# A change to a kernel

A Trainium2 kernel in Tile. Each change is traced through the code before it is run; then its result is given, and at the end why.

## The kernel

This version passes the check below. Parts that the changes do not touch are left out, as marked.

~~~python
from contextlib import ExitStack
import concourse.bass as bass
import concourse.tile as tile
from concourse import mybir
from concourse._compat import with_exitstack
F32 = mybir.dt.float32
I32 = mybir.dt.int32
AF = mybir.ActivationFunctionType
OP = mybir.AluOpType
AX = mybir.AxisListType
P = 128
D = 128
H = 2
C = D // H
MSG = 64
TD = 32
ED = TD + MSG
GT = 4
GE = GT * P
# ... lines 20 to 34 left out
T = 8
CE = T * P
NN = P // H
NQ = 4
GN = NN // NQ
GH = P // NQ
QE = CE // NQ
NC = 104
NG = NQ * NC
EW = ED + 1
BITS = 8
# ... lines 46 to 51 stand in the diff
ROOT = D ** -0.5
LN_EXP = 6
SQRT = 3
# ... lines 55 to 61 stand in the diff
    NB = -(-N // P)
    NP = NB * P
    NF = N // P
    NR = N - NF * P
    EP = next(p for p in range(P, 0, -1) if E % p == 0)
    EC = E // EP
    G = E // GE + NB
    const = ctx.enter_context(tc.tile_pool(name="const", bufs=1))
    dram = ctx.enter_context(tc.tile_pool(name="dram", bufs=1, space=bass.MemoryType.DRAM))
# ... lines 71 to 80 left out
    ident = const.tile([P, P], F32, name="ident")
    nc.vector.tensor_scalar(ident, jp, 0.0, None, op0=OP.is_equal)
    before = const.tile([P, P], F32, name="before")
    nc.vector.tensor_scalar(before, jp, 0.0, None, op0=OP.is_gt)
# ... lines 85 to 92 left out
        nc.sync.dma_start(t, bass.AP(tensor=ap.tensor, offset=ap.offset, ap=[[0, P], [1, n]]))
# ... lines 94 to 98 left out
    order = ctx.enter_context(ExitStack())
    op = order.enter_context(tc.tile_pool(name="order", bufs=1))
    dsti = op.tile([EP, EC], I32, name="dsti")
    nc.sync.dma_start(dsti, dst.rearrange("(p j) -> p j", j=EC))
    srci = op.tile([EP, EC], I32, name="srci")
# ... lines 104 to 110 stand in the diff
    nc.sync.dma_start(xall[:, :NF, :], x[:NF * P, :].rearrange("(b p) d -> p b d", p=P))
    nv = const.tile([P, NB], F32, name="nv")
    nc.vector.memset(nv, 0.0)
    nc.sync.dma_start(nv[:, :NF], node_vec[:NF * P].rearrange("(b p) -> p b", p=P))
    if NR:
        nc.sync.dma_start(nv[:NR, NF:NF + 1], node_vec[NF * P:N].rearrange("(p a) -> p a", a=1))
    wt = {}
    for c, w in ((1, conv1), (2, conv2)):
# ... lines 119 to 130 left out
        nc.vector.tensor_scalar(bqs, bq, 1.0 / C ** 0.5, None, op0=OP.mult)
        wt[c] = (wq, bqs, wkvs, bkvs, we)
    tw = bcast("tw", time_w, TD)
    tb = bcast("tb", time_b, TD)
    bng = column("bng", bn_g)
    bnb = column("bnb", bn_b)
# ... lines 137 to 143 stand in the diff
        nc.scalar.dma_start(flat[:, s:s + n], zeros[:, :n])
    hi_i = op.tile([EP, EC], I32, name="hi_i")
    nc.vector.tensor_scalar(hi_i, dsti, 7, None, op0=OP.arith_shift_right)
    lo_i = op.tile([EP, EC], I32, name="lo_i")
    nc.vector.tensor_scalar(lo_i, dsti, P - 1, None, op0=OP.bitwise_and)
    hi = op.tile([EP, EC], F32, name="hi")
    nc.vector.tensor_copy(hi, hi_i)
    lo1 = op.tile([EP, EC], F32, name="lo1")
    nc.vector.tensor_scalar(lo1, lo_i, 1.0, None, op0=OP.add)
    srcf = op.tile([EP, EC], F32, name="srcf")
    nc.vector.tensor_copy(srcf, srci)
    with tc.tile_pool(name="ow", bufs=2) as ow, tc.tile_pool(name="ops", bufs=1, space=bass.MemoryType.PSUM) as ops:
        per = op.tile([EP, NB], F32, name="per")
        for b in range(NB):
            oh = ow.tile([EP, EC], F32, name="oh")
# ... lines 159 to 181 left out
        rows = const.tile([P, G], I32, name="rows")
        nc.vector.tensor_scalar(rows, blk, float(P), row, op0=OP.mult, op1=OP.add)
# ... lines 184 to 186 left out
        fresh = const.tile([P, G], F32, name="fresh")
# ... lines 188 to 190 left out
        for b in range(NB):
            oh = ow.tile([EP, EC], F32, name="oh")
            nc.vector.tensor_scalar(oh, hi, float(b), None, op0=OP.is_equal)
            run = ow.tile([EP, EC], F32, name="run")
            nc.vector.tensor_tensor_scan(run, ones[:EP, 0:1].to_broadcast([EP, EC]), oh, off[:, b:b + 1],
                                         OP.mult, OP.add)
            hit = ow.tile([EP, EC], F32, name="hit")
            nc.vector.tensor_mul(hit, run, oh)
# ... lines 199 to 205 stand in the diff
        pq = psum.tile([P, GE], F32, name="pq", tag="pq")
        nc.tensor.matmul(pq[:, :n * P], wq, hT, start=True, stop=True)
        qs = work.tile([P, 4, P], F32, name="qs", tag="qs")
# ... lines 209 to 211 left out
        kv = work.tile([P, 4, w], F32, name=f"kv{c}", tag="kv")
# ... lines 213 to 220 left out
    with tc.tile_pool(name="pw", bufs=2) as pw, tc.tile_pool(name="pps", bufs=2, space=bass.MemoryType.PSUM) as pps:
        for b0 in range(0, NB, 4):
# ... lines 223 to 231 left out
    with tc.tile_pool(name="rw", bufs=3) as rwp:
# ... lines 233 to 246 left out
    srcs = const.tile([P, G, GT], I32, name="srcs")
    dloc = const.tile([P, G, GT], F32, name="dloc")
    def encode(r, kv, work):
        def t3(name):
            return work.tile([P, GT, TD], F32, name=name)
        shape = [P, GT, TD]
# ... lines 253 to 265 left out
        nc.vector.tensor_scalar(h, z, COS[-1], None, op0=OP.mult)
        for a in COS[-2:0:-1]:
            nc.vector.scalar_tensor_tensor(h, h, a, z, op0=OP.add, op1=OP.mult)
        nc.scalar.activation(r[:, :, :TD], h, AF.Copy, bias=COS[0])
    def conv(c, kv_d, qt_d, agg_d):
        we = wt[c][4]
# ... lines 272 to 278 stand in the diff
            p_pt = cs.enter_context(tc.tile_pool(name=f"p_pt{c}", bufs=2, space=bass.MemoryType.PSUM))
            p_av = cs.enter_context(tc.tile_pool(name=f"p_av{c}", bufs=1, space=bass.MemoryType.PSUM))
# ... lines 281 to 286 left out
            def front(g):
# ... lines 288 to 297 left out
                nc.gpsimd.indirect_dma_start(out=qt, out_offset=None, in_=qt_d,
                                             in_offset=bass.IndirectOffsetOnAxis(ap=rowsg, axis=0))
                kv = load.tile([P, GT, w], F32, name="kv")
                for t in range(GT):
                    nc.gpsimd.indirect_dma_start(out=kv[:, t, :], out_offset=None, in_=kv_d,
                                                 in_offset=bass.IndirectOffsetOnAxis(ap=srcs[:, g, t:t + 1], axis=0))
# ... lines 304 to 327 left out
            def back(g, qt, kve, kt, mask):
# ... lines 329 to 337 left out
                mp = work.tile([P, H], F32, name="mp")
# ... lines 339 to 345 left out
                keep = work.tile([P, H], F32, name="keep")
# ... lines 347 to 350 left out
                for h in range(H):
                    nc.scalar.activation(s[:, h, :], s[:, h, :], AF.Exp, bias=neg[:, h:h + 1],
                                         accum_out=sums[:, h:h + 1])
                    pp = p_pt.tile([P, GT, P], F32, name="pp")
# ... lines 355 to 375 left out
                nc.gpsimd.indirect_dma_start(out=agg_d, out_offset=bass.IndirectOffsetOnAxis(ap=rowsg, axis=0),
                                             in_=res, in_offset=None)
# ... lines 378 to 381 left out
    conv(1, kv1_d, qt1_d, agg1_d)
    with ExitStack() as bs:
# ... lines 384 to 390 stand in the diff
            nc.sync.dma_start(a[:, :n], agg1_d[b0 * P:(b0 + n) * P, :].rearrange("(b p) d -> p b d", p=P))
            nc.vector.tensor_add(a[:, :n], a[:, :n], skip[:, b0:b0 + n])
            pt = pps.tile([P, GE], F32, name="pt")
            for i in range(n):
                nc.tensor.transpose(pt[:, i * P:(i + 1) * P], a[:, i, :], ident)
            nc.scalar.copy(hT[:, b0 * P:(b0 + n) * P], pt[:, :n * P])
        mu = one.tile([P, 1], F32, name="mu")
        nc.vector.tensor_reduce(mu, hT[:, :N], AX.X, OP.add)
        nc.vector.tensor_scalar(mu, mu, 1.0 / N, None, op0=OP.mult)
        nc.vector.tensor_scalar(hT, hT, mu, None, op0=OP.subtract)
# ... lines 401 to 409 left out
        for b0 in range(0, NB, 4):
# ... lines 411 to 415 left out
    with tc.tile_pool(name="ln", bufs=2) as ln:
        nb = 7
        for b0 in range(0, NB, nb):
            n = min(nb, NB - b0)
            shape = [P, n, D]
# ... lines 421 to 443 left out
def load_features(nc, pl, x, node_vec):
    N = x.shape[0]
    NF = N // P
    NR = N - NF * P
    rows = pl.rows = pl.hT[:, :NF * (1 + D)].rearrange("p (b d) -> p b d", d=1 + D)
    pl.cuts = list(zip(range(0, NF, 12), [*range(12, NF, 12), NF]))
    nc.sync.dma_start(pl.times, node_vec[:NF * P].rearrange("(p b) -> p b", b=NF))
    for i, (b0, b1) in enumerate(pl.cuts):
        nc.sync.dma_start(rows[:, b0:b1, 1:], x[:NF * P, :].rearrange("(p b) d -> p b d", b=NF)[:, b0:b1])
        if i == 0:
            nc.sync.dma_start(pl.rest[:NR, 1:], x[NF * P:N, :])
            nc.sync.dma_start(pl.rest[:NR, 0:1], node_vec[NF * P:N].rearrange("(p a) -> p a", a=1))
def pass_features(nc, pl, dram, N):
    NF = pl.rows.shape[1]
    pl.xv_d = dram.tile([N, 1 + D], F32, name="xv_d")
    to = pl.xv_d[:NF * P, :].rearrange("(p b) d -> p b d", b=NF)
    for i, (b0, b1) in enumerate(pl.cuts):
# ... lines 461 to 465 left out
def room(nc, pl, const, c, w, brief=None):
    wq, wk = ((brief or const).tile([P, D], F32, name=f"{name}{c}") for name in ("fwq", "fwk"))
    web, ws = (const.tile([P, D], F32, name=f"{name}{c}") for name in ("fwe", "fws"))
    bq, bk = (const.tile([P, 1], F32, name=f"{name}{c}") for name in ("fbq", "fbk"))
    nc.gpsimd.memset(web[ED:], 0.0)
    pl.raw[c] = (wq, wk, web, bq, bk)
    pl.web[c] = web
    pl.ws[c] = ws
    return ((wq, w["Wq"]), (wk, w["Wk"]), (web[:ED], w["We"]), (bq, w["bq"].rearrange("(p a) -> p a", a=1)),
            (bk, w["bk"].rearrange("(p a) -> p a", a=1)), (web[ED:EW], w["bv"].rearrange("(a d) -> a d", a=1)),
            (ws, w["Ws"]))
def load_column(eng, const, name, ap):
    t = const.tile([P, 1], F32, name=name)
    eng.dma_start(t, ap.rearrange("(p a) -> p a", a=1))
    return t
def broadcast(nc, const, name, ap, n):
    t = const.tile([P, n], F32, name=name)
    nc.sync.dma_start(t, bass.AP(tensor=ap.tensor, offset=ap.offset, ap=[[0, P], [1, n]]))
    return t
def load_others(nc, pl, const, conv2, bn_g, bn_b):
    for i, (to, ap) in enumerate(pl.later):
# ... lines 487 to 489 left out
    pl.bs2 = broadcast(nc, const, "fbs2", conv2["bs"], D)
    yield
    pl.bng = load_column(nc.sync, const, "fbng", bn_g)
    pl.bnb = load_column(nc.sync, const, "fbnb", bn_b)
    yield
def matrices(nc, pl, c, const, bank, brief=None):
    wq, wk, web, bq, bk = pl.raw[c]
    turned = []
    for i, w in enumerate((wq, wk, web)):
        pt = bank()
        nc.tensor.transpose(pt, w, pl.ident)
        t = (brief or const).tile([P, P], F32, name=f"ftr{c}{i}")
        if i < 2:
            nc.scalar.copy(t, pt)
        else:
            nc.vector.memset(t, 0.0)
            nc.vector.tensor_copy(t[:, :ED], pt[:, :ED])
            nc.vector.tensor_copy(t[:, ED:EW], bk)
        turned.append(t)
        yield
    wqt, wkt, wett = turned
    for i, kt in enumerate((wkt, wett)):
        for h in range(H):
            r = slice(h * C, (h + 1) * C)
            pm = bank()
            nc.tensor.matmul(pm, wqt[r, :], kt[r, :], start=True, stop=True)
            a = const.tile([P, P], F32, name=f"fm{c}{h}{i}")
            nc.scalar.activation(a, pm, AF.Copy, scale=-1.0 / C ** 0.5)
            pb = bank()
            nc.tensor.matmul(pb[:, 0:1], kt[r, :], bq[r, :], start=True, stop=True)
            b = const.tile([P, 1], F32, name=f"fb{c}{h}{i}")
            nc.vector.tensor_scalar(b, pb[:, 0:1], -1.0 / C ** 0.5, None, op0=OP.mult)
            pl.mats[c].append((a, b))
            yield
    if c == 0:
        pl.mats[c].append((pl.ws[0], pl.bs1))
def codes(nc, pl, const, mw, bank):
    cn = mw.tile([P, P], F32, name="fcn")
    nc.vector.memset(cn, 0.0)
    bits = mw.tile([P, BITS], I32, name="fnbits")
    nc.vector.tensor_tensor(bits, pl.lanes.to_broadcast([P, BITS]), pl.bitm, OP.bitwise_and)
    nc.vector.tensor_scalar(cn[:, ED:ED + BITS], bits, 0.0, APART, op0=OP.not_equal, op1=OP.mult)
# ... lines 532 to 539 stand in the diff
        pg = bank()
        pl.step = nc.tensor.matmul(pg, a, fT, start=True, stop=True)
        if i == 2 * H:
            skip = work.tile([P, GE], F32, name="fskip", tag="fskip", bufs=1)
            nc.scalar.activation(skip, pg, AF.Identity, bias=b)
            nc.scalar.dma_start(pl.skip_d[:, b0 * GE:(b0 + 1) * GE], skip)
        elif i < H:
            nc.scalar.activation(o[:, :, i, 0], pg, AF.Identity, bias=b)
        else:
            nc.vector.scalar_tensor_tensor(
                o[:, :, i - H, 1].rearrange("p (b n) -> p b n", n=P), pg.rearrange("p (b n) -> p b n", n=P), b,
                pl.code[:, None, :].to_broadcast([P, GE // P, P]), op0=OP.add, op1=OP.add)
# ... lines 552 to 573 stand in the diff
    N = x.shape[0]
    E = dst.shape[0]
    NP = pl.NP
    hT = pl.hT
    ident, wv, web, tw, tb = pl.ident, pl.wv, pl.web, pl.tw, pl.tb
    const = ctx.enter_context(tc.tile_pool(name="fconst", bufs=1))
    dram = ctx.enter_context(tc.tile_pool(name="fdram", bufs=1, space=bass.MemoryType.DRAM))
    h_d = dram.tile([N + NN, D], F32, name="h_d")
    hn_d = dram.tile([N, D], F32, name="hn_d")
    at_round = [0]
    stats = const.tile([P, -(-N // GE), 6], F32, name="fstats")
# ... lines 585 to 591 stand in the diff
        if k == NC - 1:
            return range(2 * g - 3, 2 * g + 1)
        return range(max(2 * g - 1, 0 if k == 0 else -1), 2 * g + 2 + (k == g == 0))
    whole = (E - (NC - 1) * CE) // P
    qpi = const.tile([P, 1], F32, name="qpi")
    nc.vector.memset(qpi, HALF_PI)
    eps = const.tile([NN, 1], F32, name="feps")
    nc.vector.memset(eps, EPS)
    place_of = pl.place_of
# ... lines 601 to 606 left out
    def targets():
        aside = pw.tile([P, GE // P, P], F32, name="fhr", bufs=2)
        none, spare, lane = aside[:, 0, :NC], aside[:, 1, :NC], aside[:, 2, :NQ]
        nc.vector.tensor_copy(lane[:, 0:1], pl.lanes)
        nc.vector.memset(lane[:, 1:2], 0.0)
        for i in range(1, NQ):
            nc.vector.tensor_scalar(lane[:, 2:3], lane[:, 0:1], GH * i - 0.5, -float(GH), op0=OP.is_gt, op1=OP.mult)
            nc.vector.tensor_add(lane[:, 1:2], lane[:, 1:2], lane[:, 2:3])
        nc.vector.tensor_add(lane[:, 3:4], lane[:, 0:1], lane[:, 1:2])
        own = lane[:, 3:4]
        nbq = pl.nbf[:, :NG].rearrange("a (c i) -> a c i", i=NQ)
        away = const.tile([1, 3, NQ, NC], F32, name="faway")
        for i in range(NQ):
            nc.vector.tensor_sub(away[:, 0, i], nbq[:, :, i], nbq[:, :, 0])
        nc.vector.tensor_sub(away[:, 1].rearrange("a i c -> a c i"), pl.nbf[:, 1:].rearrange("a (c i) -> a c i", i=NQ), nbq)
        nc.vector.tensor_scalar(away[:, 1], away[:, 1], 0.0, None, op0=OP.max)
        past = const.tile([1, NQ, NC], F32, name="fpast")
# ... lines 624 to 629 stand in the diff
                nc.tensor.matmul(pg[q * GH:(q + 1) * GH, i, :NC], pl.ones[0:1, :GH], away[:, i, q], start=True, stop=True)
        nc.vector.tensor_scalar(none, pg[:, 1, :NC], float(H), own, op0=OP.mult, op1=OP.is_le)
        nc.vector.tensor_scalar(target, pg[:, 0, :NC], float(H), own, op0=OP.mult, op1=OP.add)
        last = pl.bank()[:, :3]
        nc.tensor.matmul(last, pl.ones[0:1], pl.nbf[:, NQ * (NC - 4):NQ * (NC - 1):NQ], start=True, stop=True)
        own = aside[:, 2, NQ:NQ + 3]
        nc.vector.scalar_tensor_tensor(own, none[:, NC - 4:NC - 1], AWAY, target[:, NC - 4:NC - 1], op0=OP.mult, op1=OP.add)
        nc.vector.scalar_tensor_tensor(own, last, float(H), own, op0=OP.mult, op1=OP.add)
        for i in range(2):
            nc.vector.tensor_scalar(closing[:, i], own[:, i:i + 2], -float(H * base(NC - 3 + i)), None, op0=OP.add)
        nc.vector.tensor_scalar(spare, pg[:, 2, :NC], float(H), lane[:, 0:1], op0=OP.mult, op1=OP.add)
        nc.vector.tensor_sub(spare, spare, target)
        nc.vector.tensor_mul(spare, spare, none)
        nc.vector.tensor_add(target, target, spare)
    AHEAD = 4
# ... lines 645 to 649 left out
    def conv(c, extra, first_blocks=None):
        cs = ExitStack()
        load = cs.enter_context(tc.tile_pool(name=f"fload{c}", bufs=6 if c else AHEAD + 3))
        work = cs.enter_context(tc.tile_pool(name=f"fwork{c}", bufs=2))
        small = cs.enter_context(tc.tile_pool(name=f"fsmall{c}", bufs=3))
        p_tr = cs.enter_context(tc.tile_pool(name=f"fp_tr{c}", bufs=4, space=bass.MemoryType.PSUM))
        p_s = cs.enter_context(tc.tile_pool(name=f"fp_s{c}", bufs=2 if c else 1, space=bass.MemoryType.PSUM))
        p_a = cs.enter_context(tc.tile_pool(name=f"fp_a{c}", bufs=2, space=bass.MemoryType.PSUM))
        pl.bank = lambda: p_tr.tile([P, GE], F32, name="fpg", tag="tr")
# ... lines 659 to 664 left out
        ring = cs.enter_context(tc.tile_pool(name=f"fring{c}", bufs=1))
# ... lines 666 to 672 left out
        def send(n=1):
            for _ in range(min(n, len(outgoing))):
                to, rows = outgoing.pop(0)
# ... lines 676 to 678 left out
        def fetch(k):
            s = ch[k] = Plan()
            s.behind = ch.get(k - 1)
# ... lines 682 to 684 left out
            for j in range(NQ * k, NQ * k + NQ):
                lo, hi = bounds(j)
# ... lines 687 to 695 stand in the diff
            if c:
                nc.sync.dma_start(s.f[:, :T * EC], ea_d[k])
            elif k < NC - 1:
                nc.sync.dma_start(s.e[:, :, attr], edge_attr_64[k * CE:(k + 1) * CE, :].rearrange("(t p) d -> p t d", p=P))
            else:
                e0 = k * CE + whole * P
                nc.vector.memset(s.e[:, whole:], 0.0)
                nc.sync.dma_start(s.e[:, :whole, attr], edge_attr_64[k * CE:e0, :].rearrange("(t p) d -> p t d", p=P))
# ... lines 704 to 707 left out
            if c == 0:
                s.skip = load.tile([P, NN], F32, name="fsk", bufs=AHEAD + 4)
                nc.sync.dma_start(s.skip, pl.skip_d[:, s.to])
            if c:
# ... lines 712 to 714 left out
                nc.sync.dma_start(s.r, res_d[s.to, :])
                send()
        def mark(k):
            e = ch[k].e
            bits = small.tile([P, T, BITS], I32, name="fbits")
            nc.vector.tensor_tensor(bits, pl.dsts[:, :, k:k + 1].to_broadcast([P, T, BITS]),
                                    pl.bitm[:, None, :].to_broadcast([P, T, BITS]), OP.bitwise_and)
            nc.vector.tensor_scalar(e[:, :, ED:ED + BITS], bits, 0.0, None, op0=OP.is_equal)
# ... lines 723 to 728 stand in the diff
                row = nc.gpsimd.indirect_dma_start(
                    out=f[:, t, :D + 1 - c], out_offset=None, in_=(h_d[:N, :] if k < RAW else hn_d) if c else pl.xv_d,
                    in_offset=bass.IndirectOffsetOnAxis(ap=pl.srcs[:, t, k:k + 1], axis=0))
                if behind is not None:
                    tc.add_manual_dep(row.ins, behind.ins.name, together, reason="the row gathers of a chunk keep TensorE's pace")
                    behind = None
        shape = [P, T, TD]
        def lead(k):
            return 3 if c else AHEAD
        def yield_first(bring):
            if not c:
                bring(range(T))
                return
            bring(range(5))
            bring(range(5, T), pl.step)
            first_blocks()
# ... lines 745 to 751 stand in the diff
        def encode(k):
            s = ch[k]
            if not args:
                args.append(work.tile([P, 2, T, TD], F32, name="farg"))
            arg = args[0][:, len(args) - 1]
            args.append(k)
            rel = work.tile([P, T], F32, name="frel")
            nc.vector.tensor_sub(rel, s.x[:, :, 0], pl.ew[:, :, k])
# ... lines 760 to 779 left out
        def turn_rows(k, u):
# ... lines 781 to 785 left out
            px = p_tr.tile([P, GE], F32, name="fpx", tag="tr")
# ... lines 787 to 793 left out
        def turn_terms(k, u, copy=nc.scalar.copy):
# ... lines 795 to 804 left out
        def score(k, bank=None):
# ... lines 806 to 842 left out
            s.pt = work.tile([P, GE], F32, name="fpt")
# ... lines 844 to 850 left out
        def gather_sums(k, bank=None):
# ... lines 852 to 889 left out
        def finish_turn(k, copy=nc.vector.tensor_copy):
            s = ch[k]
            for i, r in enumerate((slice(P, 2 * P), slice(0, P))):
                if fixed(k):
                    nc.tensor.matmul(s.po[:, i], s.behind.a[:, r], s.sel[:, 0], start=True, stop=False)
                    step = nc.tensor.matmul(s.po[:, i], s.a[:, r], s.sel[:, 1], start=False, stop=True)
                else:
                    step = nc.tensor.transpose(s.po[:, i], s.a[:, r], s.sel[:, 0])
# ... lines 898 to 914 left out
        def complete(k):
# ... lines 916 to 929 left out
            nc.vector.scalar_tensor_tensor(res, po[:NN, 0], 1.0, s.r, op0=OP.mult, op1=OP.add, accum_out=mean)
            nc.vector.tensor_scalar(mean, mean, -1.0 / D, None, op0=OP.mult)
            off = small.tile([NN, 1], F32, name="foff")
            nc.vector.tensor_scalar(off, mean, ROOT, None, op0=OP.mult)
            var = small.tile([NN, 1], F32, name="fvar")
            sq = small.tile([NN, D], F32, name="fsq")
            nc.scalar.activation(sq, res, AF.Square, bias=off, scale=ROOT, accum_out=var)
            done.append((s.to, res, mean, var))
# ... lines 938 to 944 stand in the diff
            for _ in range(n):
                next(gen, None)
        with cs, tc.manual_schedule():
# ... lines 948 to 951 left out
            for k in range(-lead(-NC), NC - 2):
                def on(j):
                    return 0 <= j < NC
                coming = [j for j in range(k + lead(k - 1), k + lead(k) + 1) if on(j)]
# ... lines 956 to 962 stand in the diff
                    send()
                elif not coming:
# ... lines 965 to 967 left out
                elif k < -1 and c:
                    for t in range(0, T, 2):
# ... lines 970 to 979 left out
                step = turn_weights(k - 1) if on(k - 1) else None
# ... lines 981 to 992 left out
                if on(k - 2):
                    step = finish_turn(k - 2)
                if k >= -1 and not filling:
                    bring((3,), step)
                step = turn_in(k + 1, 0) if on(k + 1) else None
# ... lines 998 to 1001 left out
                step = turn_in(k + 1, 1) if on(k + 1) else None
# ... lines 1003 to 1116 left out
            for _ in extra:
                pass
            for rows in done:
                store(*rows)
# ... lines 1121 to 1128 stand in the diff
            rows = turned_rows(b0)
            nc.vector.bn_stats(stats[:, b0], hT[:, r0:r0 + n])
            yield
            put_rows(h_d, b0, *rows)
            yield
        def turned_rows(b0, rows=None):
            r0 = b0 * GE
            n = -(-min(GE, N - r0) // P)
            pt = pl.bank().rearrange("p (b d) -> p b d", d=P)
            for i in range(n):
                step = nc.tensor.transpose(pt[:, i], hT[:, r0 + i * P:r0 + (i + 1) * P], ident)
            if rows is None:
                rows = pw.tile([P, GE // P, P], F32, name="fhr", bufs=2)
            nc.vector.tensor_copy(rows[:, :n], pt[:, :n])
            return rows, step
        def put_rows(to, b0, rows, step):
            r0 = b0 * GE
            n = min(GE, N - r0)
            full = n // P
            if full:
                nc.sync.dma_start(to[r0:r0 + full * P, :].rearrange("(b p) d -> p b d", p=P), rows[:, :full])
            left = n - full * P
            for a, b in ((0, left // 16 * 16), (left // 16 * 16, left)):
                if a < b:
                    nc.sync.dma_start(to[r0 + full * P + a:r0 + full * P + b, :], rows[a:b, full])
            return step
        def put_last(r0, n):
# ... lines 1156 to 1163 left out
            if full < nb:
                nc.scalar.copy(rows[:n - full * P, full], pt[:n - full * P, full])
# ... lines 1166 to 1169 left out
        def rest():
            def second():
# ... lines 1172 to 1178 stand in the diff
                for _ in range(2):
                    next(others, None)
                    yield
            yield from others
            needs = [max(k for k in range(NC - 1) if bounds(NQ * k)[0] < (b0 + 1) * GE) for b0 in blocks[:-2]]
            for b0, k in enumerate(needs):
                while at_round[0] < 3 + k:
                    yield
# ... lines 1187 to 1190 left out
        with tc.manual_schedule():
# ... lines 1192 to 1234 left out
            with tc.tile_pool(name="fpp2", bufs=3, space=bass.MemoryType.PSUM) as pp, tc.manual_schedule():
                pl.bank = lambda: pp.tile([P, GE], F32, name="fpg")
# ... lines 1237 to 1241 left out
                pb = pp.tile([P, 2, P], F32, name="fpb", bufs=1)
# ... lines 1243 to 1253 left out
def tile_gnn_resnorm(ctx: ExitStack, tc: tile.TileContext, x, src, dst, edge_attr_64, edge_weight, node_vec,
                     time_w, time_b, conv1, conv2, bn_g, bn_b, out):
    nc = tc.nc
    N = x.shape[0]
    E = src.shape[0]
    keep = ctx.enter_context(tc.tile_pool(name="keep", bufs=1))
    made = ctx.enter_context(tc.tile_pool(name="made", bufs=1, space=bass.MemoryType.DRAM))
    nbs = keep.tile([1, NG], I32, name="nbs")
    oki = keep.tile([1, 1], I32, name="oki")
    got = Plan()
    with tc.tile_pool(name="plan", bufs=1) as pl, tc.tile_pool(name="planw", bufs=2) as mw, \
            tc.tile_pool(name="planp", bufs=2, space=bass.MemoryType.PSUM) as pp, tc.manual_schedule():
        left = E - (NC - 1) * CE
        NP = got.NP = -(-(N + NN) // GE) * GE
        got.hT = keep.tile([P, NP], F32, name="fhT")
        nc.gpsimd.memset(got.hT[:, N // P * (1 + D):], 0.0)
# ... lines 1270 to 1275 stand in the diff
        drows = pl.tile([NC, CE + 1], I32, name="drows")
        nc.gpsimd.memset(drows[96:, left:], PAD)
        srows = pl.tile([NC, CE], I32, name="srows")
        nc.gpsimd.memset(srows[96:, left:], 0)
        erows = pl.tile([NC, CE], F32, name="erows")
        nc.gpsimd.memset(erows[96:, left:], 0.0)
        def rows(eng, to, flat, n, parts=((0, 96), (96, NC - 1)), end=None):
            for r0, r1 in parts:
                eng.dma_start(to[r0:r1], bass.AP(tensor=flat.tensor, offset=flat.offset + r0 * CE, ap=[[CE, r1 - r0], [1, n]]))
            if end or end is None and len(parts) > 1:
                eng.dma_start(to[NC - 1:, :left], flat[(NC - 1) * CE:].rearrange("(a e) -> a e", a=1))
        for eng, r0, r1 in ((nc.sync, 0, 48), (nc.scalar, 48, 96), (nc.scalar, 96, NC - 1)):
# ... lines 1288 to 1301 stand in the diff
        nc.gpsimd.iota(jpp, pattern=[[1, P]], base=0, channel_multiplier=-1)
        lane_i = keep.tile([P, 1], I32, name="lane_i")
        nc.gpsimd.iota(lane_i, pattern=[[0, 1]], base=0, channel_multiplier=1)
        bitm = got.bitm = keep.tile([P, BITS], I32, name="fbitm")
        nc.gpsimd.memset(bitm[:, 0:1], PAD)
        for i in range(1, BITS):
            nc.gpsimd.memset(bitm[:, i:i + 1], 1 << (i - 1))
# ... lines 1309 to 1324 stand in the diff
        def columns(t, to):
            if t.dtype != F32:
                f = mw.tile([NC, CE], F32, name="rowf")
                nc.vector.tensor_copy(f, t[:, :CE])
                t = f
            for t0 in range(0, T, 4):
                pt = pp.tile([P, 4, NC], F32, name="fpx")
# ... lines 1332 to 1350 stand in the diff
        prior = pl.tile([1, NC, NQ], F32, name="prior")
        nc.vector.memset(prior[:, 0:1, 0:1], -1.0)
        nc.vector.tensor_copy(prior[:, :, 1:], py[:, :NQ - 1, :NC].rearrange("a i c -> a c i"))
        nc.vector.tensor_copy(prior[:, 1:, 0], py[:, NQ - 1, :NC - 1])
        at = starts.rearrange("a c i -> a (c i)")
        ahead = prior.rearrange("a c i -> a (c i)")
        nbf = got.nbf = keep.tile([1, NG + 1], F32, name="nbf")
        first = NG - NQ
        nc.vector.memset(nbf[:, 0:1], 0.0)
        nc.vector.tensor_tensor_scan(nbf[:, 1:first], most[:, 1:first], at[:, 1:first], 0.0, OP.add, OP.min)
# ... lines 1361 to 1372 stand in the diff
        nc.vector.tensor_scalar(edge[:, 2:3], ends[:, 0, 0:1], N - P + 0.5, None, op0=OP.is_lt)
        nc.vector.scalar_tensor_tensor(most[:, 0:NQ], ends[:, 0], 0.0, nbf[:, first:NG], op0=OP.add, op1=OP.is_ge,
                                       accum_out=edge[:, 3:4])
        nc.vector.scalar_tensor_tensor(most[:, 0:NQ - 1], ends[:, 1, :NQ - 1], 0.0, nbf[:, first + 1:NG], op0=OP.add,
                                       op1=OP.is_lt, accum_out=edge[:, 4:5])
        for i, (of, limit, op) in enumerate(((nbf[:, first - 1:first], N - NN - GN - 0.5, OP.is_lt),
                                             (nbf[:, first - NQ:first - NQ + 1], N - NN + 0.5, OP.is_gt),
                                             (nbf[:, first - 1:first], N - GN + 0.5, OP.is_gt),
                                             (at[:, first:first + 1], N - NN - 0.5, OP.is_lt),
# ... lines 1382 to 1417 stand in the diff
    got.nbs = nbs
    ok = nc.values_load(oki[0:1, 0:1], min_val=0, max_val=1)
# ... lines 1420 to 1426 stand in the diff
    import numpy as np
    import concourse.bacc as bacc
    nc = bacc.Bacc("TRN2", target_bir_lowering=False, num_devices=1)
    given, args = {}, {}
    for name, a in arrays.items():
        a = np.ascontiguousarray(a)
        given[f"in_{name}"] = a
        args[name] = nc.dram_tensor(f"in_{name}", a.shape, mybir.dt.from_np(a.dtype), kind="ExternalInput").ap()
# ... lines 1435 to 1445 left out
~~~

## The check

Each version is built for the chip and then run in the instruction-level simulator with its race detector on. The run must end, and the outputs must be finite and agree with the reference within bounds. A version can fail by a data race, a semaphore race, a deadlock, NaN or inf, wrong values, a read of memory that it has not written, or a refusal by the build. The simulator fills memory that was never written with NaN and refuses most reads of bytes that still belong to an earlier tile. Tile gives a tile its slot at its first write; tiles of one tag take their slots in the order in which the code first writes them, while other ready work may be reordered; a deadlock over slots is found when the kernel is built.

## Change 1, to the kernel above

~~~diff
--- before.py
+++ after.py
@@ -46,6 +46,8 @@
 PAD = 1 << 13
 EC = ED + 2 * BITS
 FW = 1 + D + EC
+RING = 7
+EARLY = 2
 APART = 2.0 ** 120
 AWAY = 2.0 ** 20
 HIGHEST = 2.0 ** 119
@@ -55,7 +57,7 @@
 SWITCH = NC - 3
 @with_exitstack
 def general(ctx: ExitStack, tc: tile.TileContext, x, src, dst, edge_attr_64, edge_weight, node_vec,
-            time_w, time_b, conv1, conv2, bn_g, bn_b, out):
+            time_w, time_b, conv1, conv2, bn_g, bn_b, out, room, columns):
     nc = tc.nc
     N = x.shape[0]
     E = src.shape[0]
@@ -104,7 +106,7 @@
     nc.sync.dma_start(srci, src.rearrange("(p j) -> p j", j=EC))
     ew = op.tile([EP, EC], F32, name="ew")
     nc.sync.dma_start(ew, edge_weight.rearrange("(p j) -> p j", j=EC))
-    xall = const.tile([P, NB, D], F32, name="xall")
+    xall, skip = (room[:, i * NB * D:(i + 1) * NB * D].rearrange("p (b d) -> p b d", d=D) for i in range(2))
     if NR:
         nc.vector.memset(xall[:, NF, :], 0.0)
         nc.sync.dma_start(xall[:NR, NF, :], x[NF * P:N, :])
@@ -137,7 +139,7 @@
     flat = rec_d.rearrange("(p r) d -> p (r d)", p=P)
     span = G * GE // P * RW
     step = RW * GT * (-(-64 // GT))
-    zeros = op.tile([P, step], F32, name="zeros")
+    zeros = columns[:, :step]
     nc.gpsimd.memset(zeros, 0.0)
     for s in range(0, span, step):
         n = min(step, span - s)
@@ -199,7 +201,6 @@
             nc.vector.tensor_add(posf, posf, hit)
         pos = op.tile([EP, EC], I32, name="pos")
         nc.vector.tensor_copy(pos, posf)
-    skip = const.tile([P, NB, D], F32, name="skip")
     def project(c, b0, n, hT, kv_d, qt_d, work, psum):
         wq, bqs, wkvs, bkvs, _ = wt[c]
         w = 2 * D + (c == 1)
@@ -272,7 +273,7 @@
         w = 2 * D + (c == 1)
         with ExitStack() as cs:
             load = cs.enter_context(tc.tile_pool(name=f"load{c}", bufs=3))
-            work = cs.enter_context(tc.tile_pool(name=f"work{c}", bufs=3))
+            work = cs.enter_context(tc.tile_pool(name=f"work{c}", bufs=2))
             state = cs.enter_context(tc.tile_pool(name=f"state{c}", bufs=2))
             p_tr = cs.enter_context(tc.tile_pool(name=f"p_tr{c}", bufs=3, space=bass.MemoryType.PSUM))
             p_s = cs.enter_context(tc.tile_pool(name=f"p_s{c}", bufs=2, space=bass.MemoryType.PSUM))
@@ -384,7 +385,7 @@
         one = bs.enter_context(tc.tile_pool(name="bn1", bufs=1))
         pw = bs.enter_context(tc.tile_pool(name="bnw", bufs=2))
         pps = bs.enter_context(tc.tile_pool(name="bnp", bufs=2, space=bass.MemoryType.PSUM))
-        hT = one.tile([P, NP], F32, name="hT")
+        hT = columns[:, :NP]
         for b0 in range(0, NB, 4):
             n = min(4, NB - b0)
             a = pw.tile([P, 4, D], F32, name="a")
@@ -532,8 +533,10 @@
     nc.vector.tensor_scalar(cn[:, ED + BITS:EC], bits, 0.0, APART, op0=OP.is_equal, op1=OP.mult)
     pt = bank()
     nc.tensor.transpose(pt, cn, pl.ident)
+    yield
     pl.code = const.tile([P, P], F32, name="fcode")
     nc.vector.tensor_copy(pl.code, pt)
+    yield
 def tables(nc, pl, c, fT, b0, work, bank):
     o = work.tile([P, GE, H, 2], F32, name="fo", tag="fo", bufs=1)
     for i, (a, b) in enumerate(pl.mats[c]):
@@ -552,22 +555,59 @@
         if i == 2 * H - 1:
             nc.scalar.dma_start(pl.tab_d[c][:, b0 * GE:(b0 + 1) * GE], o)
         yield
-def turn_features(nc, pl, mp, N):
+def turn_features(nc, pl, bank, N):
     xT = pl.xT
     NF = pl.rows.shape[1]
-    nc.vector.memset(xT[:, N:], 0.0)
     lanes = xT[:, :NF * P].rearrange("d (p b) -> d b p", b=NF)
     for b0 in range(0, NF, 4):
         n = min(4, NF - b0)
-        px = mp.tile([P, 4, P], F32, name="fpx")
+        px = bank().rearrange("p (i n) -> p i n", n=P)
         for i in range(n):
             nc.tensor.transpose(px[:, i], pl.rows[:, b0 + i, 1:], pl.ident)
-        eng = nc.scalar.copy if b0 // 4 % 2 else nc.vector.tensor_copy
-        eng(lanes[:, b0:b0 + n], px[:, :n])
+        nc.scalar.copy(lanes[:, b0:b0 + n], px[:, :n])
+        yield
     if N > NF * P:
-        px = mp.tile([P, 4, P], F32, name="fpx")
+        px = bank().rearrange("p (i n) -> p i n", n=P)
         nc.tensor.transpose(px[:, 0], pl.rest[:, 1:], pl.ident)
-        nc.vector.tensor_copy(xT[:, NF * P:N], px[:, 0, :N - NF * P])
+        nc.scalar.copy(xT[:, NF * P:N], px[:, 0, :N - NF * P])
+        yield
+def split_rows(pl, slot):
+    f = pl.ring[:, slot % RING]
+    return (f, f[:, :T * EC].rearrange("p (t d) -> p t d", d=EC),
+            f[:, T * EC:].rearrange("p (t d) -> p t d", d=1 + D))
+def pick_times(nc, pl, pool, bank, srows, node_vec):
+    N = node_vec.shape[0]
+    NA = -(-N // P)
+    hi_i = pool.tile([EARLY, CE], I32, name="fhi")
+    nc.vector.tensor_scalar(hi_i, srows[:EARLY], 7, None, op0=OP.arith_shift_right)
+    hi = pool.tile([EARLY, CE], F32, name="fhif")
+    nc.vector.tensor_copy(hi, hi_i)
+    lo_i = pool.tile([P, T, EARLY], I32, name="flo")
+    nc.vector.tensor_scalar(lo_i, pl.srcs[:, :, :EARLY], P - 1, None, op0=OP.bitwise_and)
+    lo = pool.tile([P, T, EARLY], F32, name="flof")
+    nc.vector.tensor_copy(lo, lo_i)
+    lane = pool.tile([P, 1], F32, name="flane")
+    nc.vector.tensor_copy(lane, pl.lanes)
+    one = pool.tile([EARLY, EARLY, NA], F32, name="fone")
+    nc.vector.tensor_copy(one, pl.ident[:EARLY, :EARLY, None].to_broadcast([EARLY, EARLY, NA]))
+    yield
+    for k in range(EARLY):
+        times = split_rows(pl, k)[2]
+        for u in range(T // 4):
+            pb = bank()
+            nc.tensor.matmul(pb[:NA], one[:, k], hi[:, u * GE:(u + 1) * GE], start=True, stop=True)
+            oh = pool.tile([NA, GE], F32, name="foh", bufs=2)
+            nc.vector.tensor_scalar(oh, pb[:NA], lane[:NA], None, op0=OP.is_equal)
+            yield
+            pc = bank().rearrange("p (i n) -> p i n", n=P)
+            for i in range(4):
+                nc.tensor.matmul(pc[:, i], oh[:, i * P:(i + 1) * P], pl.hours, start=True, stop=True)
+            for i in range(4):
+                t = u * 4 + i
+                junk = pool.tile([P, P], F32, name="fjunk", bufs=2)
+                nc.vector.scalar_tensor_tensor(junk, pl.place_of, lo[:, t, k:k + 1], pc[:, i], op0=OP.is_equal,
+                                               op1=OP.mult, accum_out=times[:, t, 0:1])
+            yield
 @with_exitstack
 def ordered(ctx: ExitStack, tc: tile.TileContext, pl, x, dst, edge_attr_64, conv2, bn_g, bn_b, out):
     nc = tc.nc
@@ -585,7 +625,7 @@
     res_d = dram.tile([NP, D], F32, name="res_d")
     ea_d = dram.tile([NC, P, T * EC], F32, name="ea_d")
     et_d = dram.tile([NC, EC, CE], F32, name="et_d")
-    xT = pl.xT = const.tile([P, NP], F32, name="fxT")
+    xT = pl.xT
     def bounds(j):
         return max(0, N - GN * (NG - j)), min(N - GN if j % NQ else N - NN, GN * j)
     def window(k, g):
@@ -624,6 +664,7 @@
         nc.vector.tensor_add(past, away[:, 0], away[:, 1])
         for q in range(NQ):
             nc.vector.tensor_sub(away[:, 2, q], past[:, NQ - 1], past[:, q])
+        yield
         pg = pl.bank().rearrange("p (i c) -> p i c", c=P)
         for i in range(3):
             for q in range(NQ):
@@ -687,9 +728,7 @@
                 s.nb.append(lo if lo == hi else N - GN * (NG - j) if j >= NG - NQ else
                             nc.sync.value_load(pl.nbs[0:1, j:j + 1], min_val=lo, max_val=hi))
             s.to = slice(base(k), base(k) + NN) if k >= NC - 3 else bass.ds(s.nb[0], NN)
-            s.f = load.tile([P, T * FW], F32, name="ff")
-            s.e = s.f[:, :T * EC].rearrange("p (t d) -> p t d", d=EC)
-            s.x = s.f[:, T * EC:].rearrange("p (t d) -> p t d", d=1 + D)
+            s.f, s.e, s.x = split_rows(pl, k + c * NC)
             attr = slice(TD, ED)
             if k == NC - 1:
                 nc.vector.memset(s.x[:, whole:], 0.0)
@@ -723,6 +762,8 @@
             nc.vector.tensor_scalar(e[:, :, ED + BITS:], bits, float(NN), None, op0=OP.min)
         def gather(k, rows, behind=None):
             f = ch[k].x
+            if c == 0 and k < EARLY:
+                return
             for t in rows:
                 if k == NC - 1 and t > whole:
                     continue
@@ -745,7 +786,8 @@
         def hide(n):
             step = None
             for b0 in hidden[:n]:
-                step = put_rows(hn_d, b0, *turned_rows(b0, small.tile([P, GE // P, P], F32, name="fhn", bufs=4)))
+                rows = small.tile([P, GE // P, P], F32, name="fhn", bufs=2) if b0 % 2 else None
+                step = put_rows(hn_d, b0, *turned_rows(b0, rows))
             del hidden[:n]
             return step
         args, turned = [], []
@@ -938,7 +980,7 @@
         def store(to, res, mean, var):
             nc.scalar.activation(var, var, AF.Ln, bias=eps)
             nc.scalar.activation(var, var, AF.Exp, scale=-0.5)
-            o = small.tile([NN, D], F32, name="fout", bufs=6)
+            o = small.tile([NN, D], F32, name="fout", bufs=4)
             nc.vector.tensor_scalar(o, res, mean, var, op0=OP.add, op1=OP.mult)
             outgoing.append((out[to, :], o))
         def pull(gen, n):
@@ -956,7 +998,7 @@
                 filling = c and k == -1
                 def bring(rows, behind=None):
                     for j in coming:
-                        gather(j, rows, behind)
+                        gather(j, rows, behind if c or j >= RING else None)
                 for j in coming:
                     fetch(j)
                 if not c:
@@ -1121,8 +1163,6 @@
             send(len(outgoing))
     NT = NP // GE
     with tc.tile_pool(name="fpw", bufs=2) as pw:
-        with tc.tile_pool(name="ftp", bufs=3, space=bass.MemoryType.PSUM) as mp, tc.manual_schedule():
-            turn_features(nc, pl, mp, N)
         def pass_rows(b0):
             r0 = b0 * GE
             n = min(GE, N - r0)
@@ -1172,7 +1212,7 @@
                 yield from load_others(nc, pl, const, conv2, bn_g, bn_b)
                 yield from matrices(nc, pl, 1, const, lambda: pl.bank()[:, :P])
             others = second()
-            targets()
+            yield from targets()
             yield
             for b0 in range(1, NT):
                 yield from tables(nc, pl, 0, xT[:, b0 * GE:(b0 + 1) * GE], b0, pw, lambda: pl.bank())
@@ -1270,6 +1310,10 @@
         got.rest = keep.tile([P, 1 + D], F32, name="fxrest")
         nc.gpsimd.memset(got.rest[96:], 0.0)
         got.times = keep.tile([P, N // P], F32, name="fnv")
+        got.ring = keep.tile([P, RING, T * FW], F32, name="fring")
+        got.xT = keep.tile([P, NP], F32, name="fxT")
+        got.hours = pl.tile([-(-N // P), P], F32, name="fhours")
+        nc.gpsimd.memset(got.hours[32:], 0.0)
         got.raw, got.web, got.ws, got.mats = {}, {}, {}, ([], [])
         got.tab_d = [made.tile([P, NP, H, 2], F32, name=f"tab{c}_d") for c in (0, 1)]
         got.skip_d = made.tile([P, NP], F32, name="skip_d")
@@ -1288,14 +1332,19 @@
             rows(eng, srows, src, CE, ((r0, r1),))
         rows(nc.scalar, srows, src, CE, (), True)
         rows(nc.scalar, drows, dst, CE + 1)
+        nc.sync.dma_start(got.hours[:N // P], node_vec[:N // P * P].rearrange("(a b) -> a b", b=P))
+        nc.sync.dma_start(got.hours[N // P:, :N % P], node_vec[N // P * P:].rearrange("(a b) -> a b", a=1))
+        load_features(nc, got, x, node_vec)
+        for to, ap in room(nc, got, keep, 0, conv1, pl):
+            nc.scalar.dma_start(to, ap)
+        got.bs1 = load_column(nc.scalar, keep, "fbs1", conv1["bs"])
         tail = pl.tile([1, 2, NQ], I32, name="tail")
         for i, at in enumerate((-3 * P - 1, P)):
             nc.scalar.dma_start(tail[:, i, :NQ - i], bass.AP(tensor=dst.tensor, offset=dst.offset + (NC - 1) * CE + at,
                                                              ap=[[1, 1], [QE, NQ - i]]))
-        load_features(nc, got, x, node_vec)
-        for to, ap in room(nc, got, keep, 0, conv1, pl):
-            nc.scalar.dma_start(to, ap)
-        got.bs1 = load_column(nc.scalar, keep, "fbs1", conv1["bs"])
+        x0 = pl.tile([P, GE // P, D], F32, name="fx0")
+        nc.sync.dma_start(x0, x[:GE, :].rearrange("(b p) d -> p b d", p=P))
+        rows(nc.sync, erows, edge_weight, CE)
         got.wv = [keep.tile([P, D], F32, name=f"fwv{c}") for c in (0, 1)]
         got.later = [*room(nc, got, keep, 1, conv2), (got.wv[1], conv2["Wv"])]
         jpp = pl.tile([P, P], I32, name="fjp")
@@ -1309,16 +1358,23 @@
         got.lanes = lane_i
         got.place_of = keep.tile([P, P], F32, name="fplace")
         nc.gpsimd.iota(got.place_of, pattern=[[1, P]], base=0, channel_multiplier=0, allow_small_or_imprecise_dtypes=True)
+        nc.gpsimd.memset(got.xT[:, N:], 0.0)
         ident = got.ident = keep.tile([P, P], F32, name="fident")
         nc.vector.tensor_scalar(ident, jpp, 0.0, None, op0=OP.is_equal)
         ones = got.ones = keep.tile([P, P], F32, name="pones")
         nc.vector.memset(ones, 1.0)
         most = pl.tile([1, NG], F32, name="most")
         nc.vector.memset(most, float(GN))
+        small = [t[:, i] for t in (pp.tile([P, 4, P], F32, name=f"fpt{j}", bufs=1) for j in range(3)) for i in range(4)]
+        fresh = iter(small)
         def bank():
-            return pp.tile([P, P], F32, name="fpt")
+            return next(fresh)
         def wide():
             return pp.tile([P, GE], F32, name="fpx")
+        def aside():
+            return pp.tile([P, GE], F32, name="ftm")
+        def turning():
+            return pp.tile([P, GE], F32, name="fxp", bufs=1)
         srcs = got.srcs = keep.tile([P, T, NC], I32, name="fsrcs")
         ew = got.ew = keep.tile([P, T, NC], F32, name="few")
         dsts = got.dsts = keep.tile([P, T, NC], I32, name="fdsts")
@@ -1332,19 +1388,35 @@
                 for i in range(4):
                     nc.tensor.transpose(pt[:, i], t[:, (t0 + i) * P:(t0 + i + 1) * P], ident[:NC, :NC])
                 nc.vector.tensor_copy(to[:, t0:t0 + 4], pt)
+        def step(gen, n=1):
+            for _ in range(n):
+                next(gen, None)
         columns(srows, srcs)
+        for k in range(EARLY):
+            to = split_rows(got, k)[2]
+            for t in range(T):
+                nc.gpsimd.indirect_dma_start(out=to[:, t, 1:], out_offset=None, in_=x,
+                                             in_offset=bass.IndirectOffsetOnAxis(ap=srcs[:, t, k:k + 1], axis=0))
         passed = pass_features(nc, got, made, N)
+        hours = pick_times(nc, got, pl, aside, srows, node_vec)
+        code = codes(nc, got, keep, mw, bank)
+        turned = turn_features(nc, got, turning, N)
+        mats = matrices(nc, got, 0, keep, bank, pl)
+        step(hours)
+        step(code)
         picked = pl.tile([NC, 2 * NQ], F32, name="picked")
         for i in range(NQ):
             nc.vector.tensor_copy(picked[:, i:i + 1], drows[:, i * QE:i * QE + 1])
             nc.vector.tensor_copy(picked[:, NQ + i:NQ + i + 1], drows[:, (i + 1) * QE - P - 1:(i + 1) * QE - P])
-        next(passed)
-        px = pp.tile([1, NQ, P], F32, name="ppick", bufs=1)
-        py = pp.tile([1, NQ, P], F32, name="ppick2", bufs=1)
+        px = aside()[:1].rearrange("a (i n) -> a i n", i=NQ)
+        py = aside()[:1].rearrange("a (i n) -> a i n", i=NQ)
         for i in range(NQ):
             nc.tensor.matmul(px[:, i, :NC], picked[:, i:i + 1], ident[:NC, :NC], start=True, stop=True)
         for i in range(NQ):
             nc.tensor.matmul(py[:, i, :NC], picked[:, NQ + i:NQ + i + 1], ident[:NC, :NC], start=True, stop=True)
+        step(passed)
+        step(code)
+        step(turned, 2)
         starts = pl.tile([1, NC + 1, NQ], F32, name="starts")
         nc.vector.memset(starts[:, NC:], float(N))
         nc.vector.tensor_copy(starts[:, :NC], px[:, :, :NC].rearrange("a i c -> a c i"))
@@ -1361,12 +1433,19 @@
         for i in range(NQ + 1):
             nc.vector.memset(nbf[:, first + i:first + i + 1], float(N - NN + GN * i))
         nc.vector.tensor_copy(nbs, nbf[:, :NG])
-        next(passed)
+        step(hours)
+        step(passed)
+        step(turned)
+        step(mats, 2)
         edge = pl.tile([1, 11], F32, name="edge")
         nc.vector.scalar_tensor_tensor(most[:, :first], ahead[:, :first], 0.0, nbf[:, :first], op0=OP.add, op1=OP.is_ge,
                                        accum_out=edge[:, 0:1])
         nc.vector.tensor_sub(most, at[:, 2:NG + 2], ahead)
         nc.vector.tensor_scalar(most, most, float(P) - 0.5, 0.0, op0=OP.is_gt, op1=OP.add, accum_out=edge[:, 1:2])
+        step(passed)
+        step(hours)
+        step(turned, 2)
+        step(hours)
         ends = pl.tile([1, 2, NQ], F32, name="ends")
         nc.vector.tensor_copy(ends[:, 0], tail[:, 0])
         nc.vector.tensor_copy(ends[:, 1, :NQ - 1], tail[:, 1, :NQ - 1])
@@ -1382,36 +1461,44 @@
                                              (nbf[:, first - NQ * 2:first - NQ * 2 + 1], N - 2 * NN + 0.5, OP.is_gt),
                                              (nbf[:, first - NQ * 3:first - NQ * 3 + 1], N - 3 * NN + 0.5, OP.is_gt))):
             nc.vector.tensor_scalar(edge[:, 5 + i:6 + i], of, limit, None, op0=op)
-        next(passed)
+        step(mats)
+        for _ in passed:
+            pass
+        step(turned)
         down = pl.tile([NC, CE], F32, name="down")
         nc.vector.tensor_tensor(down, drows[:, 1:], drows[:, :CE], OP.is_lt)
         worst = pl.tile([NC, 1], F32, name="worst")
         nc.vector.tensor_reduce(worst, down, AX.X, OP.add)
-        for _ in passed:
-            pass
-        pb = pp.tile([1, 1], F32, name="pb", tag="one", bufs=1)
+        step(mats, 2)
+        pb = small[0][0:1, 0:1]
         nc.tensor.matmul(pb, worst, ones[:NC, 0:1], start=True, stop=True)
         wrong = pl.tile([1, 1], F32, name="wrong")
         nc.vector.tensor_copy(wrong, pb)
-        x0 = pl.tile([P, GE // P, D], F32, name="fx0")
-        nc.scalar.dma_start(x0, x[:GE, :].rearrange("(b p) d -> p b d", p=P))
-        rows(nc.scalar, erows, edge_weight, CE)
         tot = pl.tile([1, 1], F32, name="tot")
         nc.vector.tensor_reduce(tot, edge, AX.X, OP.add)
         nc.vector.tensor_add(tot, tot, wrong)
         nc.vector.tensor_scalar(oki, tot, 0.0, None, op0=OP.is_equal)
-        columns(drows, dsts)
-        for _ in matrices(nc, got, 0, keep, bank, pl):
+        for _ in mats:
             pass
-        codes(nc, got, keep, mw, bank)
         pt = wide()
         for i in range(GE // P):
             nc.tensor.transpose(pt[:, i * P:(i + 1) * P], x0[:, i], ident)
         xT0 = pl.tile([P, GE], F32, name="fxT0")
         nc.vector.tensor_copy(xT0, pt)
-        for _ in tables(nc, got, 0, xT0, 0, mw, wide):
+        step(turned)
+        columns(drows, dsts)
+        table = tables(nc, got, 0, xT0, 0, mw, wide)
+        step(table, 4)
+        step(turned)
+        step(hours)
+        columns(erows, ew)
+        step(table)
+        step(hours)
+        step(turned)
+        for _ in hours:
+            step(turned)
+        for _ in turned:
             pass
-        columns(erows, ew)
         got.tw = broadcast(nc, keep, "ftw", time_w, TD)
         got.tb = broadcast(nc, keep, "ftb", time_b, TD)
         nc.sync.dma_start(got.wv[0], conv1["Wv"])
@@ -1420,7 +1507,8 @@
     with tc.If(ok > 0):
         ordered(tc, got, x, dst, edge_attr_64, conv2, bn_g, bn_b, out)
     with tc.If(ok < 1):
-        general(tc, x, src, dst, edge_attr_64, edge_weight, node_vec, time_w, time_b, conv1, conv2, bn_g, bn_b, out)
+        general(tc, x, src, dst, edge_attr_64, edge_weight, node_vec, time_w, time_b, conv1, conv2, bn_g, bn_b, out,
+                got.ring.rearrange("p k w -> p (k w)"), got.xT)
 _PRE = "L0_gnn_"
 _WEIGHTS = [m + n for n in ("q", "k", "v", "e", "s") for m in "Wb" if m + n != "be"]
 def launch_program(arrays):
~~~

### Trace

**Step 1. The hunks, in order.**
- Constants: `RING = 7`, `EARLY = 2`.
- `general`: gains `room, columns`. `xall` and `skip` become slices of `room`, `zeros` and `hT` slices of `columns`, and the pool `work{c}` goes 3 to 2.
- `codes`: two yields.
- `turn_features`: becomes a generator taking `bank`, with copies on ScalarE.
- New `split_rows` and `pick_times`.
- `ordered`: `xT` from `pl.xT`; a yield in `targets`; `fetch` uses ring slot `k + c * NC`; `gather` skips chunks 0 and 1 of conv 0.
- `hide` alternates tags `fhn` and `fhr`; `fout` bufs 6 to 4; `behind` dropped for early chunks; the `ftp` pool removed.
- Planner: new `ring`, `fxT`, `fhours`; loads reordered; PSUM tags `fpt0..2`, `fpx`, `ftm`, `fxp`; early gathers from `x`; generators interleaved by `step`.
- `general` is called with `got.ring` and `got.xT`.

**Step 2. PSUM count in the planner.** `fpt0`, `fpt1`, `fpt2` at bufs=1 take 3 banks. `fpx` takes 2, `ftm` takes 2 and `fxp` takes 1. The sum is 8, exactly the 8 banks per partition; `ppick`, `ppick2` and `one` are gone.

**Step 3. Does `next(fresh)` run out?** `small` holds 3 × 4 = 12 entries. `codes` takes 1. `matrices` takes 3 for the transposes and 2 × 2 × 2 = 8 in the inner loops. The total is 12. `pb = small[0][0:1, 0:1]` is a direct index. `small[0]` went to `codes` at the first `step(code)`, and its reader `tensor_copy(pl.code, pt)` is traced at the second, before `pb` is written.

**Step 4. Packed banks and row tiles.** `matmul(pm, wqt[r, :], kt[r, :])` uses partitions 0-63 for h=0 and 64-127 for h=1. Both now land in one bank: `small[4]`, `[5]` for h=0 and `[6]`, `[7]` for h=1. The Trainium skill's PSUM page says writes from different row tiles of one tiling mode into one bank × quadrant collide. Can they overlap? The order is matmul [4], ACT read of [4], matmul [5], DVE read of [5], then matmul [6]. The tiles share a tensor, and same-bank accesses by two engines in one tensor are serialized, so matmul [6] waits for the DVE read, which waited for matmul [5]. At [7] to [8] the tile changes to `fpt2`, a different bank. At [9] to [10] a DVE read separates them again. The collision is excluded. Start flags clear bits across the bank, but every group is one matmul with start and stop, so no partial sum is lost.

**Step 5. The arithmetic of `pick_times`.** `one[:, k]` is [2, NA] with row k all ones, so `pb[a, e] = hi[k, e]`. `oh` compares it with `lane[:NA]`. `pc[:, i]` is `oh` block i transposed, times `hours`, giving `hours[hi(e), :]` on partition e. The mask `place_of == lo[:, t, k]` selects one column, and the accumulator writes `times[:, t, 0:1]`. Edge u·512 + i·128 + p equals t·128 + p with t = 4u + i, so the layout agrees with `srcs[:, t, k]`. For k=1, u=1, i=3: t=7, columns 896 to 1023 of row 1. The STT has one PSUM input, `pc`; the others are SBUF. This is legal.

**Step 6. Are all of `hours` written?** Rows below N//P come by DMA. The last row gets `:N % P`, and its tail comes from `memset(got.hours[32:])`, traced before the DMA. No NaN enters the K sum.

**Step 7. Ring columns for chunks 0 and 1.** Column 0 is the time and columns 1.. are x, matching `xv_d` rows of 1 + D. The early gathers write `to[:, t, 1:]` and the accumulators write column 0. `hours` is drained by `for _ in hours`, so all 16 columns are written before `ordered`. `fetch(0)` only adds the attributes and does not clear `s.x`.

**Step 8. Ring reuse.** In conv 0 at iteration k, chunk k+4 goes over k-3, distance 7, the same as the old bufs `AHEAD + 3`. Conv 1 had 6 and now has 7. Chunk 103 is slot 5 and conv 1 chunk 0 is 104 % 7 = 6, so the rotation continues. A reader traced after the overwrite might have left the old slot rotation unable to release, and the old version built. Dependencies on one kept tile order the writes.

**Step 9. Generators drained.** `mats` is emptied before `tables`, so the fifth entry `(pl.ws[0], pl.bs1)` is appended; `bs1` is loaded earlier. `table` gets 4 + 1 = 5 steps for 5 entries, so the `fskip` store is emitted. `turned` is emptied, and `pl.xT[:, N:]` is zeroed by GpSimd. `px` and `py` use both `ftm` slots and are read by `starts` and `prior` before the next `step(hours)` writes a third.

**Step 10. Aliases in `general`.** The ring is 7 × 1928 = 13496 floats. Chunk windows advance at most 64 nodes over 104 chunks, which suggests NB ≤ 52 and 2 × 52 × 128 = 13312, which fits. `zeros` is read by the DMAs before `hT` overwrites it, and this is tracked. RW is in a left-out line, so `step` against NP is not formed.

**Step 11. Fewer buffers.** `hide` alternates two `fhn` with two `fhr`, the same four in total. `fout` at 4: the tail does `for rows in done: store(*rows)` before `send(len(outgoing))`. `fetch` sends two and `not coming` sends two, which limits the backlog, but the length of `done` depends on lines left out. `work{c}` at 2 depends on how `front` and `back` overlap, also left out.

**Step 12. The yield in `targets`.** `away` and `past` are in `fconst` at bufs=1 with distinct names, and `aside` holds one of two `fhr` slots. The first reader of `target` outside `targets` is left out; a single extra pull is the only shift shown.

**Step 13. Space.** The ring is 53984 bytes and replaces seven `ff` buffers of 7712, the same sum in `ordered` conv 0. Conv 1 grows by one of them, offset partly by smaller `fhn` and `fout`. `general` trades at most about 52 KiB of `xall` and `skip` for the ring. The totals cannot be formed.

**Step 14. Weighing.** No printed line fails. The riskiest new access is the row-tile pair in one packed bank, closed by the DVE read of `pb[:, 0:1]` between h=0 and h=1. What remains is a slot deadlock from `fout` or `work{c}`, then space. The forecast is a pass.

Verdict before the run: it passes the check (chance of passing: 72 in 100).

### Result

The version passed the check. It also gave the right result on a Trainium2 chip.

## Why change 1 passed

A near version read memory that it had not written, or went out of bounds:

~~~text
RuntimeError: Attempt to read data for sbuf tensor fhours_80 (id: 13) accessed memory that's partially uninitialized
~~~

From that version to this one:

~~~diff
--- before.py
+++ after.py
@@ -1333,4 +1333,6 @@
         rows(nc.scalar, srows, src, CE, (), True)
         rows(nc.scalar, drows, dst, CE + 1)
+        nc.sync.dma_start(got.hours[:N // P], node_vec[:N // P * P].rearrange("(a b) -> a b", b=P))
+        nc.sync.dma_start(got.hours[N // P:, :N % P], node_vec[N // P * P:].rearrange("(a b) -> a b", a=1))
         load_features(nc, got, x, node_vec)
         for to, ap in room(nc, got, keep, 0, conv1, pl):
~~~

The easiest place to break is `got.hours`, a new tile that the planner reads as a matmul operand: `nc.tensor.matmul(pc[:, i], oh[:, i * P:(i + 1) * P], pl.hours, start=True, stop=True)`. This reads every row and all 128 columns.

Three writers cover the tile. `nc.gpsimd.memset(got.hours[32:], 0.0)` reaches rows 32 and up only. `got.hours[:N // P]` is filled from `node_vec`, and `got.hours[N // P:, :N % P]` fills the start of the last row, whose tail keeps the memset's zeros.

The near version lacks both loads, so nothing writes rows 0 to 31. Its message names `fhours_80` and says "partially uninitialized", which fits: the memset rows are written, the others not. That the reader is this matmul is likely; the message names only the tile.

The rule comes from the message and the checker: unwritten SBUF may as a rule not be read as a matmul operand. The one-hot `oh` cannot excuse such a row, because the contraction reads all of them. Memset and loads overlap; the memset is traced first, and Tile orders the overlapping writes. That the last row's tail is zeroed needs `N // P` of at least 32. N is not printed; the clean run agrees with it.

The trace in hindsight. The forecast was right. Step 6 decided it: it names all three writers of `hours` and that no NaN enters the K sum, which is what the near version lost. It left unsaid that the tail needs `N // P` of at least 32. Recounted: 8 banks in step 2, 12 entries in step 3, 16 time columns in step 7, slots 5 and 6 in step 8, 5 table entries in step 9, 53984 bytes in step 13. Step 10's NB bound is a guess, and step 8 leans on the old version having built. Steps 11 and 12 rest on left-out lines, and step 13 formed no total. The result settles the doubts over build space and slot deadlock; whether the run enters `general` is not shown, so its values stay open.

To carry over. When a change adds a tile that a matmul contracts over, list its writers row by row and column by column, including which rows a partial memset such as `[32:]` leaves to the loads. A one-hot partner does not make an unwritten row safe.
